# A change to a kernel

A Trainium2 kernel in raw Bass. Each change is traced through the code before it is run; then its result is given, and at the end why.

## The inputs

From the reference program:

~~~python
kernel_name = 'mk_adaln_d1_jaxref_r4_5d569c'
~~~

The reference program's inputs, by name, type and shape:

~~~text
L0_attn_x: float32 [4, 2048, 256]
L0_attn_head_dim_mask: int32 [128]
L0_attn_w_q: float32 [256, 128]
L0_attn_w_k: float32 [256, 128]
L0_attn_w_v: float32 [256, 128]
L0_attn_w_o: float32 [128, 256]
L0_ffn_shared_gate: float32 [512, 256]
L0_ffn_shared_up: float32 [512, 256]
L0_ffn_shared_down: float32 [256, 512]
L0_ffn_gate_w: float32 [8, 256, 512]
L0_ffn_up_w: float32 [8, 256, 512]
L0_ffn_down_w: float32 [8, 512, 256]
L0_ffn_router_w: float32 [8, 256]
L0_ffn_routing_bias: float32 [8]
L0_c: float32 [4, 256]
L0_wmod: float32 [256, 1536]
~~~

## The kernel

This version passes the check below. Parts that the changes do not touch are left out, as marked.

~~~python
from contextlib import ExitStack
from itertools import chain
import numpy as np
import concourse.bass as bass
from concourse import mybir
F32 = mybir.dt.float32
F32R = mybir.dt.float32r
BF16 = mybir.dt.bfloat16
I32 = mybir.dt.int32
U32 = mybir.dt.uint32
ALU = mybir.AluOpType
ACT = mybir.ActivationFunctionType
# ... lines 13 to 24 left out
def attention_phase(nc, d, x, cT_in, wmod, wqkv, wo, mask, router_w, router_bias):
    NB, S, H = x.shape
    D = P
    HC = H // P
    NT = S // P
    GQ = 256
    NG = S // GQ
    ALL = NB * NG
    SCALE = float(D) ** -0.5
    PAIR = 1024
    HALF = NT // 2
    RING = 3 * HALF
    QS = NG + 1
    with ExitStack() as ctx:
        sb = lambda n, s, t: ctx.enter_context(nc.sbuf_tensor(n, s, t))
        sem = lambda n: ctx.enter_context(nc.semaphore(n))
# ... lines 41 to 50 left out
        v_hi, v_lo = ([region(f"{n}{a}", [P, NT, D], F32R, at(4 * a + k + 2)) for a in range(2)]
# ... lines 52 to 95 left out
        early_hi = pT_hi[:, 0:NT, :].rearrange("p (m c) q -> p m c q", c=HC)
        early_lo = pT_lo[:, 0:NT, :].rearrange("p (m c) q -> p m c q", c=HC)
# ... lines 98 to 123 left out
        x1_v = d.x1.rearrange("(b p t) h -> b p t h", p=P, t=NT)
# ... lines 125 to 148 left out
        def ring(G, k):
            return (NT * G + k) % RING
# ... lines 151 to 219 left out
        def _(pool):
            d.set_constants(pool)
            def reciprocal_deviation(m):
                pool.wait_ge(stats_done, 4 * m + 4)
                pool.tensor_scalar(veps[:, m % 3, :], mv[:, m % 3, :, 1], EPS, None, ALU.add).then_inc(rstd_done, 1)
# ... lines 225 to 266 left out
            pool.tensor_scalar(row_buf[:, 1, 0:H], row_buf[:, 1, 0:H], 1.0, None, ALU.add).then_inc(row_fix, 1)
# ... lines 268 to 414 left out
        def _(pe):
# ... lines 416 to 517 left out
            def values(G, h):
# ... lines 519 to 526 left out
                for k in range(HALF * h, HALF * h + HALF):
                    mm = product(pe, o_bank[:, 0:GQ], v_hi[b % 2][:, k, :], v_lo[b % 2][:, k, :],
                                 pT_hi[:, ring(G, k), :], pT_lo[:, ring(G, k), :], k == 0, k == NT - 1)
# ... lines 530 to 585 left out
        def _(dve):
# ... lines 587 to 627 left out
            dve.tensor_scalar(ce[:], ce[:], 1.0, None, ALU.add).then_inc(silu_c, 1)
# ... lines 629 to 637 left out
            dve.tensor_scalar(mod_cols[:, 1], cols[:, 1], 1.0, None, ALU.add).then_inc(mod_fix, 1)
# ... lines 639 to 677 left out
            def denominators(G):
                dve.wait_ge(exp_done, 4 * G + 4)
                dve.tensor_reduce(den[:, G % 2, :], esum[:, G % 2, :, :], AX_X, ALU.add).then_inc(den_done, 1)
# ... lines 681 to 685 left out
            def residual(G):
# ... lines 687 to 689 left out
                for c in range(2):
                    tile = XR[:, G % 3, c, :]
                    dve.scalar_tensor_tensor(out=tile, in0=y_bank[:, H * c:H * c + H],
                                             scalar=rden[:, G % 2, c:c + 1], in1=tile,
                                             op0=ALU.mult, op1=ALU.add).then_inc(x1_done, 1)
# ... lines 695 to 768 left out
    sem = lambda n: ctx.enter_context(nc.semaphore(f"{tag}_{n}"))
# ... lines 770 to 878 left out
    return d.h_rows[m // d.GS % d.ring][:, :, m % d.GS, 0:d.row - 4]
def both_halves(d, m, k):
    H = d.row - 4
    b = m // d.TB
    return d.mod_rows[:, b:b + d.NB // 2 + 1:d.NB // 2, k * H:k * H + H]
def both_rows(t, k):
    first = k // 2 % 2
    return t[:, first:3:2 - first, :, k % 2, :]
def normalise_rows(act, d, m):
    for part in range(2):
        n = m + d.steps * part
        act.activation(rows_at(d, m)[:, part, :], d.Z[:, d.home(n), :], ACT.Identity, scale=d.rstd[:, n:n + 1],
                       bias=d.offset[:, n:n + 1]).then_inc(d.norm_done, 1)
def scale_rows(dve, d, m):
    dve.wait_ge(d.norm_done, 2 * m + 2)
    dve.tensor_tensor(rows_at(d, m), rows_at(d, m), both_halves(d, m, 2), ALU.mult).then_inc(d.scaled_done, 1)
def shift_rows(dve, d, m):
    dve.wait_ge(d.scaled_done, m + 1)
    dve.tensor_tensor(rows_at(d, m), rows_at(d, m), both_halves(d, m, 1), ALU.add).then_inc(d.rows_ready, 1)
def turn_rows_of(pe, d, bank, m):
    HC = (d.row - 4) // P
    pe.wait_ge(d.rows_ready, m + 1)
    for c in range(2 * HC):
        mm = pe.transpose(bank[:, P * c:P * c + P], rows_at(d, m)[:, c // HC, P * (c % HC):P * (c % HC) + P], d.ident[:])
    mm.then_inc(d.xT_mm, 1)
def turned_both(bank):
    return bank[:, 0:4 * P].rearrange("p (s c t) -> p s c t", s=2, c=2)
def both_high(act, d, bank, m, k):
    act.wait_ge(d.xT_mm, m + 1)
    act.activation(both_rows(d.xT_hi, k), turned_both(bank), ACT.Copy).then_inc(d.xT_hi_done, 1)
def both_low(dve, d, bank, m, k):
    dve.wait_ge(d.xT_hi_done, m + 1)
    dve.tensor_tensor(both_rows(d.xT_lo, k), turned_both(bank), both_rows(d.xT_hi, k).bitcast(F32),
                      ALU.subtract).then_inc(d.xT_lo_done, 1)
def join_statistics(dve, d, b):
    tb = slice(d.TB * b, d.TB * b + d.TB)
    mean = lambda k: d.stats1[:, tb, 3 * k + 1]
    second = lambda k: d.stats1[:, tb, 3 * k + 2]
    gap, both, squares = d.mean_gap[:, tb], d.mean_sum[:, tb], d.squares[:, tb]
    dve.tensor_tensor(gap, mean(0), mean(1), ALU.subtract).then_inc(d.moments, 1)
    dve.tensor_tensor(both, mean(0), mean(1), ALU.add).then_inc(d.moments, 1)
    dve.tensor_tensor(squares, second(0), second(1), ALU.add).then_inc(d.moments, 1)
    dve.wait_ge(d.moments, 5 * b + 3)
    dve.scalar_tensor_tensor(out=gap, in0=gap, scalar=(d.row - 4) / 4.0, in1=gap,
                             op0=ALU.mult, op1=ALU.mult).then_inc(d.moments, 1)
    dve.wait_ge(d.moments, 5 * b + 4)
    dve.tensor_tensor(squares, squares, gap, ALU.add).then_inc(d.moments, 1)
def deviations(pool, d, b):
    tb = slice(d.TB * b, d.TB * b + d.TB)
    pool.wait_ge(d.moments, 5 * b + 5)
    pool.tensor_scalar(d.mean_gap[:, tb], d.squares[:, tb], 1.0 / (d.row - 4), EPS, ALU.mult, ALU.add
                       ).then_inc(d.rstd_done, 1)
    pool.wait_ge(d.rstd_done, 2 * b + 1)
    pool.tensor_tensor(d.rstd[:, tb], d.mean_gap[:, tb], d.minus_half[:], ALU.pow).then_inc(d.rstd_done, 1)
def offsets(dve, d, first, last):
    tb = slice(d.TB * first, d.TB * last + d.TB)
    dve.wait_ge(d.rstd_done, 2 * last + 2)
    dve.scalar_tensor_tensor(out=d.offset[:, tb], in0=d.mean_sum[:, tb], scalar=-0.5, in1=d.rstd[:, tb],
                             op0=ALU.mult, op1=ALU.mult).then_inc(d.offset_done, 1)
def keep_busy(pe, d, out, n):
    for _ in range(n):
        pe.matmul(out[:, 0:4 * P].rearrange("p (k n) -> p k n", k=4), d.before[:],
                  d.ones[:].unsqueeze(1).to_broadcast([P, 4, P]), start=True, stop=True)
def columns_of(parts, lo_at, o, n):
    return lambda c: parts[:, o + n * c:o + n * c + n], lambda c: parts[:, lo_at + o + n * c:lo_at + o + n * c + n]
def ffn_phase(nc, d, out):
    E, I, W, ROW = d.E, d.I, d.piece, d.row
    H = ROW - 4
    HC, IC = H // P, I // P
    NB, NT, TB = d.NB, d.NT, d.TB
    T = P * NT
    STEPS = d.steps
    ALL = STEPS + d.extra
    B = d.blocks
    NP = d.pairs
    L0 = ALL + 2 * NP
    LATE = NT - ALL
    GROUPS = len(d.groups)
    GS = STEPS // GROUPS
    RING = d.ring
# ... lines 959 to 964 stand in the diff
    for i in range(LATE):
        chunks_of.append([])
        goal = len(chunk_order) + (0 if i < 4 else 1 if i % 2 and i > 9 else 2)
        if i >= FIRST + 4 and i % 2 == 0:
            chunks_of[i].append((ALL + i - 4) // C)
        while len(chunk_order) + len(chunks_of[i]) < goal:
            chunks_of[i].append(next(resting))
        first = len(chunk_order)
        chunk_order += chunks_of[i]
        chunks_of[i] = list(range(first, len(chunk_order)))
    assert len(chunk_order) == CHUNKS - 2
    chunk_order += [CHUNKS - 1, CHUNKS - 2]
    assert sorted(chunk_order) == list(range(CHUNKS))
    PIECE = I
    PIECES = 4 * W // PIECE
    Z, rows = d.Z, d.mod_rows
    with ExitStack() as ctx:
        sb = lambda n, s, t: ctx.enter_context(nc.sbuf_tensor(n, s, t))
        sem = lambda n: ctx.enter_context(nc.semaphore(n))
        f = gated_blocks(ctx, nc, d, "f", L0 + LATE, H, I)
        w_hi_done, w_lo_done = sem("w_hi_done"), sem("w_lo_done")
        x_bank, l_bank, r_bank = f.bank[3], f.bank[6], f.bank[7]
        rw_both, bias = d.rw_both, d.bias_col
        rw_hi = rw_both[:, :, 0:E]
        spare = d.spare
        SLOT = 2 * GS * ROW
        in_slot = lambda ap: ap.rearrange("p (s t h) -> p s t h", s=2, t=GS)
        of_two = lambda ap: ap.rearrange("p (a n) -> p a n", a=2)
        more, more_at = d.more, d.more_at
        h_rows = d.h_rows = [d.h_rows[0]] + [in_slot(part[:, o:o + SLOT])
                                             for part, o in ((spare, 4 * W), (more, 0), (more, SLOT))]
        early_norm, early_vt, early_gys = (of_two(spare[:, SLOT + 2 * H * k:SLOT + 2 * H * k + 2 * H]) for k in range(3))
        assert SLOT + 6 * H <= 4 * W
        gys = [early_gys, of_two(more[:, 0:2 * H])]
        f.fourth = [nc.alloc_sbuf_tensor_at(n, [P, I], F32R, offset=more_at + 4 * (2 * H + I * k))
                    for k, n in enumerate(("aT_hi3", "aT_lo3"))]
        o = 2 * H + 2 * I
        late_norm = of_two(more[:, o:o + 2 * H])
        assert o + 2 * H <= SLOT
        h = more[:, SLOT:SLOT + 4 * ROW].rearrange("p (s t h) -> p s t h", s=2, t=2)
        o = SLOT + 4 * ROW
        y, late_vt = (of_two(more[:, o + 2 * H * k:o + 2 * H * k + 2 * H]) for k in range(2))
        assert o + 4 * H <= 2 * SLOT
        rstd, offset = d.rstd, d.offset
        ride = sb("ride", [P, 2, 2, 4], F32)
# ... lines 1010 to 1016 stand in the diff
        same, coded, pick1, rest, pick2 = (three(n) for n in ("same", "coded", "pick1", "rest", "pick2"))
        chosen_bf = three("chosen_bf", BF16)
        slot = rest
        best1, code1, best2, code2, total, gap, place2 = (
            sb(n, [P, GS, 2], F32) for n in ("best1", "code1", "best2", "code2", "total", "gap", "place2"))
        base = sb("base", [P, GROUPS + 1, E], F32)
        place_i = sb("place_i", [P, 2, NT], I32)
        count = sb("count", [P, E], F32)
        nblocks = sb("nblocks", [P, E], F32)
        ends = sb("ends", [P, E], F32)
        starts = sb("starts", [P, E + 1], F32)
        moved = sb("moved", [P, E + 1], F32)
        jump = sb("jump", [P, E], F32)
        PLAN_GROUP = GROUPS - 4
        behind = h_rows[PLAN_GROUP % RING].rearrange("p s t h -> p (s t h)")[:, 0:B * E].rearrange(
            "p (m e) -> p m e", e=E)
        over = behind[:, 0:d.most, :].rearrange("p m e -> p (m e)").rearrange("p (e m) -> p e m", e=E)
        moved_by = sb("moved_by", [P, B], F32)
        PACKS = NP // 2 + 1
        expert_of = sb("expert_of", [1, B + 1], F32)
        packed = sb("packed", [1, PACKS], F32)
        free_i = sb("free_i", [1, E], I32)
        x_loaded, gate_loaded = d.x_loaded, sem("s_gate_loaded")
        router_split, offset_done = d.router_split, d.offset_done
        norm_done, scaled_done, rows_ready = d.norm_done, d.scaled_done, d.rows_ready
        single_done, vt_done = sem("single_done"), sem("f_vt_done")
        gy_done = sem("gy_done")
        logit_mm, logit_copied, logit_turned = sem("logit_mm"), sem("logit_copied"), sem("logit_turned")
        logit_done, prob_done = sem("logit_done"), sem("prob_done")
        route, rank_mm, placed = sem("route"), sem("rank_mm"), sem("placed")
        sent = [sem(f"sent{i}") for i in range(RING)]
        free_known, padded, plan = sem("free_known"), sem("padded"), sem("plan")
        h_in = [sem("h_in0"), sem("h_in1")]
        y_sent = [sem("y_sent0"), sem("y_sent1")]
        y_copied, ride_done, told = sem("y_copied"), sem("ride_done"), sem("told")
# ... lines 1052 to 1057 stand in the diff
        ROUTE = SCORED + 6
        PLAN = 20 + E - 1
        ONCE = 16 * 2 * 2 * GS
        LOG_E = E.bit_length() - 1
        shared_weights = [columns_of(d.w_shared, 3 * W, W * k, n) for k, n in enumerate((I, I, H))]
        y_v = d.y_rows[0:2 * T, :].rearrange("(k p t) h -> k p t h", k=2, p=P)
        half = lambda j, par: j // 2 if isinstance(j, int) else (j - par) // 2
        SPLIT_AT = STEPS + 6
        def at(j):
            return slice(j, j + 1) if isinstance(j, int) else ds(j, 1)
        def pairs(eng, step):
            for j in range(4):
                step(j, j % 2)
            with eng.Fori(2, NP // 2 - 1) as i:
                step(2 * i, 0)
                step(2 * i + 1, 1)
            for j in range(NP // 2 * 2 - 2, NP):
                step(j, j % 2)
        def experts(eng, j):
            at_pack = at(j // 2 if isinstance(j, int) else half(j, 0))
            packed = eng.value_load(d.table[0:1, 1, at_pack], min_val=0, max_val=E ** 4 - 1)
            return [(packed >> (LOG_E * k)) & (E - 1) for k in range(4)]
        def raw_half(e, n):
            parts = d.w_all[:, ds(e & 1, 1) if not isinstance(e, int) else slice(e, e + 1), 0:2 * W].bitcast(F32)
            return parts.rearrange("p o (a n) -> p (o a) n", n=I)[:, :, I // 2 * n:I // 2 * n + I // 2]
        def of_half(t, n):
            return t[:, :, I // 2 * n:I // 2 * n + I // 2]
        def place_of(j, par, n):
            return ALL + 2 * j + n, ALL + 2 * par + n
        def home(m):
            return m % 3 if m < ALL else (0, 3, 1, 2)[(m - ALL) % 4]
        def step_of(s):
            return STEPS + s if s < d.extra else L0 + s - d.extra
        def single_norm(s):
            return early_norm[:, s % 2, :] if s < d.extra else late_norm[:, s % 2, :]
        def single_vt(s):
            return early_vt[:, s % 2, :] if s < d.extra else late_vt[:, s % 2, :]
        def shared_count(m):
            return m + 1 if m < ALL else ALL + m - L0 + 1
        def tile_of(m):
            return m if m < ALL else m - 2 * NP
        @block.sync
        def _(sp):
            sp.dma_start(rows[:, :, 0:H], d.mod_d.rearrange("o (b n) -> o b n", b=NB)[:, :, 3 * H:4 * H]
                         .to_broadcast([P, NB, H])).then_inc(gate_loaded, 16)
            for j in range(2):
                for k in range(HC):
                    src = d.mod_d.rearrange("o (b j c p) -> p (o j) c b", b=NB, j=4, c=HC)[:, j + 1, k, :]
                    sp.dma_start(d.mod_cols[:, j, k, :], src, allow_slow_non_contiguous=True).then_inc(gate_loaded, 16)
            for semaphore, value in d.x1_stored:
                sp.wait_ge(semaphore, value)
            for b in range(NB):
                if b not in d.first_half:
                    d.load_rows(sp, b)
            sp.wait_ge(d.s_const, d.n_tables)
            sp.dma_start(d.x_rows[d.spare_row:d.spare_row + 2 * P * E, :].rearrange("(e p) h -> p e h", p=P),
                         d.pad[:].unsqueeze(1).to_broadcast([P, 2 * E, ROW])).then_inc(padded, 16)
            def load_weights(e, k, n):
                o = n * k
                part, at_w = (o // W) % 2, o % W
                src = d.raw[e][part] if o < 2 * W else d.w_parts[(3 + e) // 3, :, part, W * ((3 + e) % 3):W * ((3 + e) % 3) + W]
                sp.dma_start(d.w_all[:, e % 2, o:o + n].bitcast(F32), src[:, at_w:at_w + n]).then_inc(d.w_ready, 16)
            for k in range(4):
                load_weights(0, k, W)
            sp.wait_ge(free_known, 1)
            for e in range(E):
                row = sp.value_load(free_i[0:1, e:e + 1], min_val=0, max_val=d.all_rows - 2 * P)
                sp.dma_start(d.x_rows[ds(row, 2 * P), :].rearrange("(e p) h -> p e h", p=P),
                             d.pad[:].unsqueeze(1).to_broadcast([P, 2, ROW])).then_inc(padded, 16)
            for b in range(NB):
                sp.wait_ge(x_loaded[b], 16)
            sp.wait_ge(gate_loaded, 80)
            sp.wait_ge(plan, PLAN)
            sp.wait_ge(f.xT_mm, ALL)
            sp.wait_ge(gy_done, ALL)
            sp.wait_ge(sent[0], ONCE * (GROUPS // RING))
            sp.wait_ge(d.w_ready, 64)
            for e in range(1, E):
                if e >= 2:
                    end = sp.value_load(d.ends_i[0:1, e - 2:e - 1], min_val=0, max_val=2 * NP)
                    hold(sp, d, f.y_mm, end + ALL)
                for k in range(PIECES):
                    load_weights(e, k, PIECE)
                    sp.wait_ge(d.w_ready, 16 * (PIECES * (e - 1) + k + 1) + 64)
# ... lines 1142 to 1147 stand in the diff
            for k in range(SLOTS):
                load(k)
            for k in range(CHUNKS):
                if k == CHUNKS - 2:
                    continue
                sp.wait_ge(out_done, k + 1)
                n = C * chunk_order[k]
                sp.dma_start(out[n // TB, :, n % TB:n % TB + C, :], Z[:, d.home(n):d.home(n) + C, :]
                             ).then_inc(stored, 16)
                if k + SLOTS < CHUNKS:
                    load(k + SLOTS)
            n = C * chunk_order[CHUNKS - 2]
            for t in range(C):
                sp.wait_ge(gy_done, ALL + FIRST + t + 1)
                sp.dma_start(out[n // TB, :, n % TB + t, :], Z[:, d.home(n + t), :]).then_inc(stored, 16)
            sp.wait_ge(stored, 16 * (CHUNKS - 1 + C))
        @block.gpsimd
        def _(pool):
            d.set_tables(pool)
            deviations(pool, d, NB - 1)
            for g, (first, size) in enumerate(d.groups):
                pool.wait_ge(rows_ready, first + size)
                pool.wait_ge(placed, 2 * g + 2)
                for i in range(size):
                    for part in range(2):
                        n = STEPS * part + first + i
                        for k in range(2):
                            pool.indirect_dma_start(
                                d.x_rows, bass.IndirectOffsetOnAxis(ap=place_i[:, k, n:n + 1], axis=0),
                                h_rows[g % RING][:, part, i, :], None).then_inc(sent[g % RING], 16)
            pool.wait_ge(padded, 16 * (E + 1))
            pool.wait_ge(plan, PLAN)
            for i in range(RING):
                pool.wait_ge(sent[i], ONCE * (GROUPS // RING))
            def load(j, par):
                row = pool.value_load(d.table[0:1, 0, at(j)], min_val=0, max_val=d.all_rows - 2 * P)
                pool.dma_start(h[:, par, :, :], d.x_rows[ds(row, 2 * P), :].rearrange("(p t) h -> p t h", t=2)
                               ).then_inc(h_in[par], 16)
            def scatter(j, par):
                for t in range(2):
                    if t == 1 or inside(j - 1, NP):
                        hold(pool, d, y_sent[1 - t], 16 * j + 16 * t)
                    hold(pool, d, y_copied, 2 * j + t + 1)
                    pool.indirect_dma_start(d.y_rows, bass.IndirectOffsetOnAxis(ap=goes_to[:, par, t:t + 1], axis=0),
                                            y[:, t, :], None).then_inc(y_sent[t], 16)
            def step(j, par):
                if inside(j + 2, NP):
                    pool.wait_ge(ride_done, j + 1)
                    hold(pool, d, f.xT_mm, 2 * j + ALL + 2)
                    load(j + 2, par)
                if inside(j - 1, NP):
                    scatter(j - 1, 1 - par)
            load(0, 0)
            load(1, 1)
# ... lines 1202 to 1207 stand in the diff
                               ).then_inc(y_sum[k % SLOTS], 16)
        @block.scalar
        def _(act):
            def normalise(m):
                if m % TB == 0:
                    act.wait_ge(offset_done, m // TB + 1)
                    for k in (m // TB, m // TB + NB // 2):
                        act.wait_ge(x_loaded[k], 16)
                g = m // GS
                if m % GS == 0 and g >= RING:
                    act.wait_ge(sent[g % RING], ONCE * (g // RING))
                normalise_rows(act, d, m)
            def normalise_single(s):
                if s >= 2:
                    act.wait_ge(f.xT_mm, step_of(s - 2) + 1)
                n = STEPS + s
                act.activation(single_norm(s), Z[:, d.home(n), :], ACT.Identity, scale=rstd[:, n:n + 1],
                               bias=offset[:, n:n + 1]).then_inc(single_done, 1)
            def single_high(s):
                m = step_of(s)
                b = (STEPS + s) // TB
                act.wait_ge(f.xT_mm, m + 1)
                if s == 0:
                    act.wait_ge(gate_loaded, 80)
                if s >= 2:
                    act.wait_ge(f.xT_lo_done, step_of(s - 2) + 1)
                for c in range(HC):
                    act.activation(single_vt(s)[:, P * c:P * c + P], x_bank[:, P * c:P * c + P], ACT.Identity,
                                   scale=d.mod_cols[:, 1, c, b:b + 1], bias=d.mod_cols[:, 0, c, b:b + 1]
                                   ).then_inc(vt_done, 1)
                act.wait_ge(vt_done, HC * s + HC)
                act.activation(f.pair_rows(f.xT_hi, m), single_vt(s).rearrange("p (c t) -> p c t", t=P),
                               ACT.Copy).then_inc(f.xT_hi_done, 1)
            def split_high(j, n, e):
                if isinstance(e, int):
                    act.wait_ge(sent[1], ONCE * (GROUPS // RING))
                    act.wait_ge(d.w_ready, 64)
                else:
                    act.wait_ge(f.up_mm, 2 * j + (ALL + n - 1))
                    act.wait_ge(d.w_ready, 16 * PIECES * e + 64)
                act.activation(of_half(d.w_cur_hi, n), raw_half(e, n), ACT.Copy).then_inc(w_hi_done, 1)
            for n in range(ALL):
                if n + 3 < STEPS:
                    normalise(n + 3)
                elif n + 3 < ALL:
                    normalise_single(n + 3 - STEPS)
                if n >= 1:
                    f.act_pair_products_high(act, n - 1, home(n - 1))
                if n + 2 < STEPS:
                    act.wait_ge(logit_mm, n // 2 + 1)
                    f.act_both_high(act, n + 2, n + 2)
                elif n + 2 < ALL:
                    single_high(n + 2 - STEPS)
                elif n + 1 == ALL:
                    f.act_two_high(act, ALL, ALL // 2 % 2)
                if n in (SPLIT_AT, SPLIT_AT + 1):
                    split_high(0, n - SPLIT_AT, 0)
                f.act_silu(act, n)
                if n < STEPS and n % 2 == 0:
                    if n == 0:
                        act.wait_ge(d.router_loaded, 32)
                    act.wait_ge(logit_mm, n // 2 + 1)
                    act.activation(logits_T[:], l_bank[0:2 * E, :], ACT.Identity, bias=bias[:]).then_inc(logit_copied, 1)
                if n < STEPS and n % GS == GS - 2:
                    act.wait_ge(logit_done, n // 2 + 1)
                    act.activation(probs[:], logits[:], ACT.Sigmoid).then_inc(prob_done, 1)
            def output(j, par, t):
                act.wait_ge(f.y_mm, 2 * j + (ALL + t + 1))
                act.wait_ge(told, 4 * j + 4)
                if inside(j - 1, NP):
                    hold(act, d, y_sent[t], 16 * j)
                act.activation(y[:, t, :], f.y_bank[t][:, 0:H], ACT.Copy, scale=score[:, par, t:t + 1]
                               ).then_inc(y_copied, 1)
            who = []
            def step(j, par):
                if par == 0:
                    who[:] = experts(act, j)
                (m, k), (m1, k1) = (place_of(j, par, n) for n in range(2))
                if isinstance(j, int) and j == NP - 2:
                    normalise_single(d.extra)
# ... lines 1288 to 1322 left out
        def _(pe):
# ... lines 1324 to 1370 left out
            def down_two(j, par, e):
                m, k = place_of(j, par, 0)
                columns = lambda o: lambda c: d.w_all[:, ds(e & 1, 1), o + H * c:o + H * c + H]
# ... lines 1374 to 1447 left out
        def _(dve):
# ... lines 1449 to 1457 left out
            def add_logits(n):
# ... lines 1459 to 1461 left out
                dve.tensor_reduce(pair, parts, AX_X, ALU.add).then_inc(logit_done, 1)
# ... lines 1463 to 1468 left out
            def shared_out(m):
                dve.wait_ge(f.y_out, shared_count(m))
                z = Z[:, d.home(tile_of(m)), :]
                dve.tensor_tensor(z, gys[m >= L0][:, m % 2, :], z, ALU.add).then_inc(gy_done, 1)
# ... lines 1473 to 1485 left out
            def choose_first(g):
# ... lines 1487 to 1494 left out
                routed(dve.scalar_tensor_tensor(out=three_d(rest), in0=three_d(pick1), scalar=-4.0,
                                                in1=three_d(probs), op0=ALU.mult, op1=ALU.add))
            def choose_second(g):
# ... lines 1498 to 1502 left out
                routed(dve.tensor_tensor(three_d(chosen_bf), three_d(pick1), three_d(pick2), ALU.add))
                assert r[0] == ROUTE * g + CHOSEN
            def scores(g):
                first, size = d.groups[g]
                routed(dve.tensor_tensor(two_d(total), two_d(best1), two_d(best2), ALU.add))
# ... lines 1508 to 1513 left out
            def place(g):
                first, size = d.groups[g]
                dve.wait_ge(rank_mm, g + 1)
                cols = 2 * size * E
                routed(dve.tensor_tensor(three_d(slot), r_bank[:, 0:cols].rearrange("p (t e) -> p t e", e=E),
                                         base[:, g, :].unsqueeze(1).to_broadcast([P, 2 * size, E]), ALU.add))
                routed(dve.tensor_tensor(base[:, g + 1, :], r_bank[:, cols:cols + E], base[:, g, :], ALU.add))
                for k, (pick, to) in enumerate(((pick1, riding(g, 1)), (pick2, place2[:]))):
                    routed(dve.tensor_tensor(three_d(coded), three_d(slot), three_d(pick), ALU.mult))
                    routed(dve.tensor_reduce(to, coded[:], AX_X, ALU.add))
                    dve.tensor_copy(in_group(place_i[:, k, :], first, size), to).then_inc(placed, 1)
                assert r[0] == ROUTE * (g + 1)
            def routing(n):
                g, i = (n - GS + 1) // GS, (n - GS + 1) % GS
                if 0 <= g < GROUPS and not (g == GROUPS - 1 and i == 3):
                    (choose_first, choose_second, scores, place)[i](g)
                if g == GROUPS - 1 and i == 2:
                    place(g)
            p = [0]
            c = d.consts
            def op(ins):
                ins.then_inc(plan, 1)
                p[0] += 1
                dve.wait_ge(plan, p[0])
            def plan_counts():
                dve.wait_ge(sent[PLAN_GROUP % RING], ONCE * (PLAN_GROUP // RING + 1))
                op(dve.tensor_tensor(count[:], base[:, GROUPS, :], d.first_row[:, 0:E], ALU.subtract))
                op(dve.tensor_tensor(over, count[:].unsqueeze(2).to_broadcast([P, E, d.most]),
                                     c.limits[:].unsqueeze(1).to_broadcast([P, E, d.most]), ALU.is_gt))
                op(dve.tensor_reduce(nblocks[:], over, AX_X, ALU.add))
            def plan_ends():
                op(dve.tensor_copy(ends[:], nblocks[:]))
                for e in range(1, E):
                    op(dve.tensor_tensor(ends[:, e:e + 1], ends[:, e - 1:e], nblocks[:, e:e + 1], ALU.add))
            def plan_starts():
                op(dve.memset(starts[:, 0:1], 0.0))
                op(dve.tensor_copy(starts[:, 1:E + 1], ends[:]))
                op(dve.scalar_tensor_tensor(out=moved[:], in0=starts[:], scalar=-2.0 * P, in1=d.first_row[:, 0:E + 1],
                                            op0=ALU.mult, op1=ALU.add))
                op(dve.tensor_tensor(jump[:], moved[:, 1:E + 1], moved[:, 0:E], ALU.subtract))
            def plan_behind():
                op(dve.tensor_tensor(behind, c.numbers[:].unsqueeze(2).to_broadcast([P, B, E]),
                                     ends[:].unsqueeze(1).to_broadcast([P, B, E]), ALU.is_ge))
                op(dve.memset(expert_of[:, 0:1], 0.0))
            def plan_experts():
                op(dve.tensor_reduce(expert_of[:, 1:], behind[0:1, :, 0:E - 1], AX_X, ALU.add))
                by_pair = expert_of[:].rearrange("o (i two) -> o i two", two=2)
                digit = [by_pair[:, 0:PACKS, 0], by_pair[:, 0:PACKS, 1],
                         by_pair[:, 1:PACKS + 1, 0], by_pair[:, 1:PACKS + 1, 1]]
                so_far = digit[3]
                for k in (2, 1, 0):
                    op(dve.scalar_tensor_tensor(out=packed[:], in0=so_far, scalar=float(E), in1=digit[k],
                                                op0=ALU.mult, op1=ALU.add))
                    so_far = packed[:]
                op(dve.tensor_copy(d.table[:, 1, 0:PACKS], packed[:]))
            def plan_moves():
                op(dve.tensor_tensor(behind, behind, jump[:].unsqueeze(1).to_broadcast([P, B, E]), ALU.mult))
            def plan_rows():
                op(dve.tensor_reduce(moved_by[:], behind, AX_X, ALU.add))
                op(dve.tensor_tensor(d.block_rows[:], c.own_rows[:],
                                     moved_by[:, 0:NP].unsqueeze(2).to_broadcast([P, NP, 2]), ALU.add))
                op(dve.tensor_copy(d.table[:, 0, 0:NP], d.block_rows[0:1, :, 0]))
                op(dve.tensor_tensor(d.ends_i[:], ends[0:1], ends[0:1], ALU.add))
                assert p[0] == PLAN, p[0]
            def rides(j, par):
                if inside(j - 2, NP):
                    dve.wait_ge(told, 4 * j - 4)
                dve.wait_ge(h_in[par], 16 * half(j, par) + 16)
                dve.tensor_copy(ride[:, par, :, :], h[:, par, :, H:H + 4]).then_inc(ride_done, 1)
            def tell(j, par):
                dve.wait_ge(ride_done, j + 1)
                if inside(j - 2, NP):
                    hold(dve, d, y_sent[1], 16 * j - 16)
                rows_of = d.block_rows[:, at(j), :].rearrange("p o t -> p (o t)")
                dve.tensor_tensor(is_first[:, par, :], ride[:, par, :, 1], rows_of, ALU.is_equal).then_inc(told, 1)
                dve.wait_ge(told, 4 * j + 1)
                dve.scalar_tensor_tensor(out=goes_to[:, par, :], in0=is_first[:, par, :], scalar=-float(T),
                                         in1=ride[:, par, :, 0], op0=ALU.mult, op1=ALU.add).then_inc(told, 1)
                dve.tensor_tensor(score[:, par, :], is_first[:, par, :], ride[:, par, :, 3], ALU.mult).then_inc(told, 1)
                dve.wait_ge(told, 4 * j + 3)
                dve.tensor_tensor(score[:, par, :], score[:, par, :], ride[:, par, :, 2], ALU.add).then_inc(told, 1)
            def split_low(j, n, e):
# ... lines 1596 to 1602 stand in the diff
                    dve.wait_ge(f.y_out, shared_count(L0 + C * c + C - 1 - ALL))
                gate = rows[:, C * c // TB, 0:H].unsqueeze(1).to_broadcast([P, C, H])
                dve.tensor_tensor(slots[:, k % SLOTS], slots[:, k % SLOTS], gate, ALU.mult).then_inc(gated_done, 1)
            def output_chunk(k):
                n = C * chunk_order[k]
                own = Z[:, d.home(n):d.home(n) + C, :]
                dve.wait_ge(gy_done, min(ALL + FIRST, max(ALL, n + C)))
                dve.wait_ge(gated_done, k + 1)
                dve.tensor_tensor(own, own, slots[:, k % SLOTS], ALU.add).then_inc(out_done, 1)
            def add_late(i):
                k = chunk_order.index((ALL + i) // C)
# ... lines 1614 to 1619 stand in the diff
            scale(2)
            shift(2)
            d.last_statistics()
            dve.wait_ge(d.stats1_done, NT)
            join_statistics(dve, d, NB - 1)
            for n in range(ALL):
                if n == 2:
                    offsets(dve, d, NB - 1, NB - 1)
                if n + 3 < STEPS:
                    scale(n + 3)
                if n >= 3:
                    gated(n - 3)
                if n + 3 < STEPS:
                    shift(n + 3)
                if n >= 3:
                    shared_out(n - 3)
                if n >= 1:
                    f.dve_pair_products_low(dve, n - 1, home(n - 1))
                if n + 2 < STEPS:
                    f.dve_both_low(dve, n + 2, n + 2)
                elif n + 2 < ALL:
                    single_low(n + 2 - STEPS)
                elif n + 1 == ALL:
                    rides(0, 0)
                    f.dve_two_low(dve, ALL, ALL // 2 % 2)
                routing(n)
                if n == STEPS + 1:
                    dve.tensor_copy(free_i[:], base[0:1, GROUPS, :]).then_inc(free_known, 1)
                f.dve_products(dve, n, f.up_home(n))
                if n in (SPLIT_AT, SPLIT_AT + 1):
                    split_low(0, n - SPLIT_AT, 0)
                if n < STEPS and n % 2 == 0:
                    add_logits(n)
                if n == STEPS + 2:
                    plan_counts()
                if n == STEPS + 3:
                    plan_ends()
                    plan_starts()
                if n == STEPS + 4:
                    plan_behind()
                    plan_experts()
                if n == STEPS + 5:
                    plan_moves()
                    plan_rows()
            who = []
            def step(j, par):
                if par == 0:
                    who[:] = experts(dve, j)
                first = isinstance(j, int) and j == 0
                (m, k), (m1, k1) = (place_of(j, par, n) for n in range(2))
                f.dve_pair_products_low(dve, m - 1, home(ALL - 1) if first else home(k + 3))
                if first:
                    gated(ALL - 3)
                    shared_out(ALL - 3)
                f.dve_products(dve, m, f.up_home(k))
                if inside(j - 1, NP):
                    split_low(j, 1, who[1 + par])
                if inside(j + 1, NP):
                    f.dve_two_low(dve, m + 2, (k + 2) // 2 % 2)
                else:
                    single_low(d.extra)
                f.dve_pair_products_low(dve, m, home(k))
                if inside(j + 1, NP):
                    split_low(j + 1, 0, who[2 + par])
                else:
                    single_low(d.extra + 1)
                tell(j, par)
                if inside(j + 1, NP):
                    rides(j + 1, 1 - par)
                if first:
                    for t in range(2):
                        gated(ALL - 2 + t)
                        shared_out(ALL - 2 + t)
                f.dve_products(dve, m1, f.up_home(k1))
            pairs(dve, step)
            for i in range(LATE):
                m = L0 + i
                if 3 <= i < 3 + FIRST:
                    gated(m - 3)
                    shared_out(m - 3)
# ... lines 1700 to 1709 left out
            gate_chunk(CHUNKS - 2)
            output_chunk(CHUNKS - 2)
            f.dve_pair_products_low(dve, last, home(last))
            add_late(LATE - 3)
            gate_chunk(CHUNKS - 1)
            output_chunk(CHUNKS - 1)
            for m in (last - 1, last):
                gated(m)
                dve.wait_ge(out_done, CHUNKS - 1)
                shared_out(m)
def constants(nc, d, sb, sem, E, NBLK):
    d.ident = sb("ident", [P, P], F32)
    d.minus_half = sb("minus_half", [P, 16], F32)
    d.before = sb("before", [P, P], BF16)
# ... lines 1724 to 1747 left out
    def set_tables(pool):
        H = d.row - 4
# ... lines 1750 to 1755 left out
        count(d.tokens[:], 1, d.NT, P * d.NT, d.NT)
        pool.memset(d.pad[:, 0:H], 0.0).then_inc(d.s_const, 1)
        count(d.pad[:, H:H + 1], 1, 1, 2 * P * d.NT, 1)
# ... lines 1759 to 1763 left out
def layer(nc, x, mask, cT_in, wmod, wqkv, wo, shared_gate, shared_up, shared_down, router_w, router_bias,
          gate_w, up_w, down_w, out):
    d = Namespace()
    NB, S, H = x.shape
    E = router_w.shape[2]
    T = NB * S
    TOP = 2
    d.NB, d.NT, d.E = NB, T // P, E
# ... lines 1772 to 1790 left out
    d.y_rows = nc.dram_tensor("y_rows", (TOP * T + P, H), F32, kind="Internal").ap()
# ... lines 1792 to 1796 left out
    with ExitStack() as ctx:
        sb = lambda n, s, t: ctx.enter_context(nc.sbuf_tensor(n, s, t))
        sem = lambda n: ctx.enter_context(nc.semaphore(n))
# ... lines 1800 to 1846 left out
        d.w_all = nc.alloc_sbuf_tensor_at("w_all", [P, 2, 4 * W], F32R, offset=at)
# ... lines 1848 to 1855 left out
        d.tokens = sb("tokens", [P, d.NT], F32)
# ... lines 1857 to 1867 left out
    H = a["wmod"].shape[0]
# ... lines 1869 to 1896 left out
~~~

## The check

Each version is built for the chip and then run in the instruction-level simulator with its race detector on. The run must end, and the outputs must be finite and agree with the reference within bounds. A version can fail by a data race, a semaphore race, a deadlock, NaN or inf, wrong values, a read of memory that it has not written, or a refusal by the build. The simulator fills memory that was never written with NaN and refuses most reads of bytes that still belong to an earlier tile.

## Change 1, to the kernel above

~~~diff
--- before.py
+++ after.py
@@ -959,6 +959,7 @@
     C = 2
     CHUNKS = NT // C
     SLOTS = 8
+    BESIDE = range(8)
     FIRST = 4
     chunk_order, chunks_of = [], []
     resting = iter(range((ALL + FIRST) // C))
@@ -1010,7 +1011,8 @@
         is_first = sb("is_first", [P, 2, 2], F32)
         score = sb("score", [P, 2, 2], F32)
         goes_to = sb("goes_to", [P, 2, 2], I32)
-        slots = d.w_all[:, 0, 0:SLOTS * C * H].bitcast(F32).rearrange("p (r t h) -> p r t h", r=SLOTS, t=C)
+        in_slots = lambda e: d.w_all[:, e, 0:SLOTS * C * H].bitcast(F32).rearrange("p (r t h) -> p r t h", r=SLOTS, t=C)
+        slots, second = in_slots(0), in_slots(1)
         three = lambda n, t=F32: sb(n, [P, GS, 2, E], t)
         logits, probs = three("logits"), three("probs")
         logits_T = sb("logits_T", [2 * E, 4 * P], F32)
@@ -1052,6 +1054,7 @@
         y_in = [sem(f"y_in{i}") for i in range(SLOTS)]
         y_sum = [sem(f"y_sum{i}") for i in range(SLOTS)]
         gated_done, out_done, stored = sem("gated"), sem("out_done"), sem("stored")
+        second_added = sem("second_added")
         block = ctx.enter_context(nc.Block())
         CHOSEN = 12
         SCORED = CHOSEN + 6
@@ -1142,6 +1145,8 @@
             def load(k):
                 n = C * chunk_order[k]
                 sp.dma_start(slots[:, k % SLOTS], y_v[0, :, n:n + C, :]).then_inc(y_in[k % SLOTS], 16)
+                if k % SLOTS in BESIDE:
+                    sp.dma_start(second[:, k % SLOTS], y_v[1, :, n:n + C, :]).then_inc(y_sum[k % SLOTS], 16)
             sp.wait_ge(f.y_mm, L0)
             for t in range(2):
                 sp.wait_ge(y_sent[t], 16 * NP)
@@ -1202,6 +1207,8 @@
             pairs(pool, step)
             scatter(NP - 1, (NP - 1) % 2)
             for k in range(CHUNKS):
+                if k % SLOTS in BESIDE:
+                    continue
                 n = C * chunk_order[k]
                 pool.wait_ge(y_in[k % SLOTS], 16 * (k // SLOTS + 1))
                 pool.dma_start(slots[:, k % SLOTS], y_v[1, :, n:n + C, :], accum_op=ALU.add
@@ -1596,7 +1603,17 @@
                 dve.wait_ge(w_hi_done, 2 * j + n + 1)
                 dve.tensor_tensor(of_half(d.w_cur_lo, n), raw_half(e, n), of_half(d.w_cur_hi, n).bitcast(F32),
                                   ALU.subtract).then_inc(w_lo_done, 1)
+            ADDED = [sum(j % SLOTS in BESIDE for j in range(k)) for k in range(CHUNKS + 1)]
+            def add_second(k):
+                if k % SLOTS in BESIDE:
+                    dve.wait_ge(y_in[k % SLOTS], 16 * (k // SLOTS + 1))
+                    dve.wait_ge(y_sum[k % SLOTS], 16 * (k // SLOTS + 1))
+                    dve.tensor_tensor(slots[:, k % SLOTS], slots[:, k % SLOTS], second[:, k % SLOTS],
+                                      ALU.add).then_inc(second_added, 1)
+                    dve.wait_ge(second_added, ADDED[k + 1])
             def gate_chunk(k):
+                if not ALL + FIRST <= C * chunk_order[k] < NT - C:
+                    add_second(k)
                 dve.wait_ge(y_sum[k % SLOTS], 16 * (k // SLOTS + 1))
                 c = chunk_order[k]
                 if ALL + FIRST <= C * c < NT - C:
@@ -1614,6 +1631,8 @@
                 m = L0 + i
                 dve.wait_ge(f.y_mm, m + 1)
                 dve.wait_ge(y_sum[k % SLOTS], 16 * (k // SLOTS + 1))
+                if (ALL + i) % C == 0:
+                    add_second(k)
                 part = slots[:, k % SLOTS, (ALL + i) % C, :]
                 dve.tensor_tensor(part, f.y_bank[m % 2][:, 0:H], part, ALU.add).then_inc(f.y_out, 1)
             dve.tensor_copy(base[:, 0, :], d.first_row[:, 0:E]).then_inc(d.base_set, 1)
~~~

### Trace

1. The diff, hunk by hunk.
 - `BESIDE = range(8)`: with `SLOTS = 8`, every `k % SLOTS` is in it.
 - `slots` becomes `in_slots(0)` (same view as before). `second` is the same range in `w_all[:, 1]`.
 - New semaphore `second_added`.
 - SP `load(k)` gains a second DMA, `y_v[1]` into `second`, incrementing `y_sum[k % SLOTS]` by 16.
 - The Pool accumulate loop now skips every k.
 - DVE gains `ADDED` and `add_second(k)`. `gate_chunk` calls it for chunks outside the late range.
 - `add_late(i)` calls it when `(ALL + i) % C == 0`.

2. Memory of `second`. Could the bytes of `w_all[:, 1]` still be in use when SP loads them? The weight loop fills `d.w_all[:, e % 2, ...]`, and E is a power of two (`LOG_E`), so the last expert sits in half 1. SP runs `sp.wait_ge(f.y_mm, L0)` before `load(0)`. L0 is `ALL + 2 * NP`, so every routed pair's down product, the last user of the expert weights, has completed. The splits by ACT and DVE precede the products that use them. SP itself waits on `w_ready` after each weight piece. The late users printed (`late_norm`, `late_vt`, `y`, `gys[1]`) are all in `more`. Closed by the `y_mm` wait, as far as the printed lines go.

3. The DRAM source. `y_v[1]` covers rows T to 2T of `y_rows`, written by the scatters. SP waits `y_sent[t]` to `16 * NP` for both t before loading, so both halves have landed. Previously Pool read `y_v[1]` from its own queue; the SP waits now order that read. Closed.

4. The removed Pool block. It carried `pool.wait_ge(y_in[...])` and the `y_sum` increments. Now `y_sum` has one kind of incrementer, the SP DMA, and `y_in` is waited by DVE in `add_second`. The two DMAs use different semaphores, so their 16 partial increments do not mix; the Trainium skill's DMA page says only the full 16 means the data landed, and each semaphore is waited to a multiple of 16. Slot 0, k = 0: waits 16 and 16. k = 8: waits 32 and 32. `load(8)` is issued after `out_done >= 1`, which DVE raises only after chunk 0's add, gate and output. So reuse of a slot in both halves is ordered. Closed.

5. Operands. `tensor_tensor` takes two SBUF inputs of F32, `[P, C, H]`, both starting at partition 0, output in SBUF over the first input. The VectorE page's concern about two SBUF inputs in different quadrants does not arise. Legal.

6. Is each chunk summed exactly once, before use? For a chunk outside the range `ALL + FIRST <= C*c < NT - C`, `gate_chunk` calls `add_second`. For a chunk inside it, two `add_late` calls serve it, one per tile, and the tile with `(ALL + i) % 2 == 0` is the chunk's first, so it sums both tiles before its own y is added to `part`. Each k therefore raises `second_added` once, and the total is CHUNKS. Values would be right if the waits pass.

7. The wait inside `add_second(k)`: `dve.wait_ge(second_added, ADDED[k + 1])`. `ADDED[k + 1]` counts the j from 0 to k with `j % SLOTS in BESIDE`, which is k + 1 here. Trips: k = 0 waits 1, k = 8 waits 9, k = CHUNKS - 1 waits CHUNKS. This presumes that the adds run in ascending k. Does DVE run them so? The late ones are called from `add_late`, ahead of their `gate_chunk`, so positions can be out of order.

8. Take the end. `chunk_order += [CHUNKS - 1, CHUNKS - 2]` gives position CHUNKS - 2 the last chunk, tiles NT - 2 and NT - 1, and position CHUNKS - 1 the chunk of tiles NT - 4 and NT - 3.
 - Position CHUNKS - 2: `C * c` is NT - 2, not below `NT - C`, so its `add_second` runs in `gate_chunk(CHUNKS - 2)`.
 - Position CHUNKS - 1: `C * c` is NT - 4, inside the range, so its add is in `add_late` for tile NT - 4, i = LATE - 4. That tile is even because NT = C * CHUNKS. Tile NT - 3 is i = LATE - 3, odd, and adds nothing.

9. The printed tail of DVE, following the left-out lines 1700 to 1709, is `gate_chunk(CHUNKS - 2)`, `output_chunk(CHUNKS - 2)`, `f.dve_pair_products_low(...)`, `add_late(LATE - 3)`, `gate_chunk(CHUNKS - 1)`, `output_chunk(CHUNKS - 1)`, and a loop with no `add_late`. No `add_late(LATE - 4)` stands there. Could it run after `gate_chunk(CHUNKS - 2)`? No printed line does so, and the left-out lines all come before that call. It has to run somewhere, since `gate_chunk(CHUNKS - 1)` waits on `y_out` for that chunk's tiles. So `add_late(LATE - 4)` precedes `gate_chunk(CHUNKS - 2)` on the DVE's in-order queue.

10. Values there. Inside `add_late(LATE - 4)`, `add_second(CHUNKS - 1)` issues its add and then waits `second_added >= CHUNKS`. The adds issued by then are at most positions 0 to CHUNKS - 3 plus this one: CHUNKS - 1. The missing increment belongs to `add_second(CHUNKS - 2)`, further down the same queue. DVE is the only engine that raises `second_added`. The wait can never pass.

11. Earlier places. For even i from 8, the chunk of tiles ALL + i - 4 and ALL + i - 3 heads `chunks_of[i]`. Step 7 has two chunks of its own in `chunks_of[7]`. If the left-out body calls `add_late` before those gates, the same blocking comes sooner; the order in the loop is left out, and the verdict does not need it.

12. Weighing. Steps 2 to 6 close the memory, source, semaphore and operand questions. Step 10 is certain on every schedule, because one engine waits for an increment that stands later in its own queue. The forecast is that DVE stops at the latest in `add_late(LATE - 4)`, SP then waits for ever for `out_done`, and the run never ends.

Verdict before the run: it deadlocks (chance of passing: 3 in 100).

### Result

The version deadlocked.

~~~text
DeadlockException: Deadlock detected!
simulate(): machine quiescent with 9 timeline(s) still parked — deadlock:
  Core 0: DVE waits for an instruction of its own.
  The program has branches, so an instruction said to be still to come may never run.
  Core 0: DVE is stuck at I-17990 (TensorTensor, kernel.py:1637): second_added (Sem229) is 7 and must be >= 9. DVE I-18001 (TensorTensor, kernel.py:1611) would add 1, but comes 6 instructions after this wait, on the same engine; 24 more instructions would add to it.
  Core 0: PE is stuck at I-15492 (EventSemaphore, just before kernel.py:825): xT_lo_done (Sem123) is 193 and must be >= 194. DVE I-17994 (TensorTensor, kernel.py:1463) would add 1, but comes 2 instructions after I-17990, where DVE is stuck; 12 more instructions would add to it.
  Core 0: SP is stuck at I-9342 (DMACopy, kernel.py:1160): out_done (Sem227) is 6 and must be >= 7. DVE I-18007 (TensorTensor, kernel.py:1628) would add 1, but comes 10 instructions after I-17990, where DVE is stuck; 25 more instructions would add to it.
  Core 0: PL is stuck at I-18416 (EventSemaphore, just after kernel.py:1196): barrier_Pool_Activation_PE_DVE_SP_gather (Sem96) is 0 and must be >= 4. ACT I-18407 (Drain, just after kernel.py:850) would add 1, but comes 88 instructions after I-11306, where ACT is
~~~

## Trying a fix

Steps 7 and 11 found this fault: DVE at I-17990 has second_added at 7 and needs 9, which is `ADDED[k + 1]` for k = 8; I-18001 follows on the same queue. The repair must count adds in issue order inside `add_second`, the one place that serves both callers.

~~~diff
--- before.py
+++ after.py
@@ -1604,5 +1604,5 @@
                 dve.tensor_tensor(of_half(d.w_cur_lo, n), raw_half(e, n), of_half(d.w_cur_hi, n).bitcast(F32),
                                   ALU.subtract).then_inc(w_lo_done, 1)
-            ADDED = [sum(j % SLOTS in BESIDE for j in range(k)) for k in range(CHUNKS + 1)]
+            added = [0]
             def add_second(k):
                 if k % SLOTS in BESIDE:
@@ -1611,5 +1611,6 @@
                     dve.tensor_tensor(slots[:, k % SLOTS], slots[:, k % SLOTS], second[:, k % SLOTS],
                                       ALU.add).then_inc(second_added, 1)
-                    dve.wait_ge(second_added, ADDED[k + 1])
+                    added[0] += 1
+                    dve.wait_ge(second_added, added[0])
             def gate_chunk(k):
                 if not ALL + FIRST <= C * chunk_order[k] < NT - C:
~~~

Each wait now asks for exactly the adds already issued on DVE, its own included, so it can always pass and still orders the sum before its reader. The calls stand in unrolled Python code, so the count follows the queue. What remains is a fault that the deadlock hid: a left-out user of `w_all[:, 1]`, or a race on a reused slot. The `y_mm` and `out_done` waits seem to cover both, so a pass is likely. Chance of passing: 87 in 100.

The patched version passed the check.

The pass confirms that counting adds in issue order cures the fault and that no further fault stood behind it in this check; the patched version was not run on a chip. The patch adds no order beyond a wait for adds already issued, and gives up no part of the change: the second loads and the DVE sums stay. The try says that the repair must count adds in issue order; any target made up only of adds issued before the wait would remove the deadlock, but one below their full count, its own included, would not order the sum before its reader. Other printed targets also come from position, such as `gated_done` and `out_done` at `k + 1`, but their increments come from `gate_chunk` and `output_chunk`, which the change does not reorder.

## Why change 1 failed

The rule comes from the code: a target on a cumulative semaphore may count only increments that can come without the wait passing, and `add_second` is not called in ascending k. Before the change each wait for a chunk's sum was on `y_sum[k % SLOTS]`, raised by Pool's DMA for that slot alone, so a late chunk's sum could be awaited before the adds of lower positions in other slots were used. In the failing run the wait for k = 8 asks for 9 adds when 7 have been issued, its own included, and the next one stands behind it on DVE.

A chip would hang too (not run): the Trainium skill's page on debugging hangs names unsatisfiable semaphore waits as a cause.

The trace in hindsight. The forecast of a deadlock was right. Step 7 found the assumption of ascending k, and step 10 showed an impossible wait for position CHUNKS - 1. The run stopped sooner, at the earlier place that step 11 raised and left open because the loop body is left out; the result settles it. Step 9 argued from left-out lines that `add_late(LATE - 4)` precedes `gate_chunk(CHUNKS - 2)`; the failing run stopped before that place, and the pass of the patched version does not show the order. That pass supports the closures in steps 2 to 6, since the patch leaves the loads, the sums and their slot waits as they were.

To carry over. When a change adds a wait on a cumulative semaphore whose target is computed from an index, list the calls in the order the engine issues them and check that the target never counts an increment that stands later in the same queue, or one on another engine that cannot come until this wait has passed.
